# Due slots of the activation-quantisation pieces in the filler schedule of the overlapped batches

A Trainium2 kernel in Tile, reviewed for correctness before it was run.

## The reference

~~~python
import numpy as np
import jax
import jax.numpy as jnp
def _softmax(x, axis=-1):
    return jax.nn.softmax(x, axis=axis)
def _gelu(x):
    return jax.nn.gelu(x, approximate=True)
def _silu(x):
    return jax.nn.silu(x)
def _sigmoid(x):
    return jax.nn.sigmoid(x)
def _layernorm(x, axis=-1, eps=1e-05):
    m = jnp.mean(x, axis=axis, keepdims=True)
    v = jnp.var(x, axis=axis, keepdims=True)
    return (x - m) / jnp.sqrt(v + eps)
def _scatter_add(tgt, idx, src, axis=0):
    return tgt.at[idx].add(src)
def _segment_sum(src, seg, n):
    return jax.ops.segment_sum(src, seg, n)
kernel_name = 'mk_cond_seq_d1_seqx_r2_8b4419'
def setup_inputs(seed: int=0):
    np.random.seed(seed)
    _w = jnp.asarray
    def _rec_inputs():
        import jax
        import jax.numpy as jnp
        _rk = jax.random.key(seed)
        x = -0.0003929 + 0.9999 * jax.random.normal(jax.random.fold_in(_rk, 1), (4, 1024, 512), jnp.float32)
        _lenS = 1024 - jax.random.randint(jax.random.fold_in(_rk, 7), (4,), 0, max(1, 1024 // 4) + 1, jnp.int32)
        _lenS2 = 1024 - jax.random.randint(jax.random.fold_in(_rk, 8), (4,), 0, max(1, 1024 // 4) + 1, jnp.int32)
        cond_256 = -0.0209273 + 1.04763 * jax.random.normal(jax.random.fold_in(_rk, 11), (4, 128), jnp.float32)
        return (x, cond_256)
    x, cond_256 = _rec_inputs()
    def _L0_cond_setup():
        import jax, jax.numpy as jnp
        import numpy as np
        EPS = 1e-06
        def act_quant(x):
            scale = 127.0 / jnp.clip(jnp.max(jnp.abs(x), axis=-1, keepdims=True), 1e-05, None)
            return jnp.clip(jnp.round(x * scale), -128.0, 127.0) / scale
        def weight_quant(w):
            scale = 1.0 / jnp.clip(jnp.mean(jnp.abs(w)), 1e-05, None)
            return jnp.clip(jnp.round(w * scale), -1.0, 1.0) / scale
        key = jax.random.key(seed)
        k0, k1, k2, k3, k4 = jax.random.split(key, 5)
        B, S, D, FF, C = (4, 2048, 512, 2048, 128)
        return {'x': jax.random.normal(k0, (B, S, D), jnp.float32), 'cond': jax.random.normal(k1, (B, C), jnp.float32), 'norm_w': jax.random.normal(k2, (D, C), jnp.float32) * 0.02, 'up_w': jax.random.normal(k3, (2 * FF, D), jnp.float32) * 0.02, 'down_w': jax.random.normal(k4, (D, FF), jnp.float32) * 0.02}
    _L0_cond_all = _L0_cond_setup()
    _L0_cond_in = {k: v for k, v in _L0_cond_all.items() if k in ('norm_w', 'up_w', 'down_w')}
    del _L0_cond_all
    return {'x': x, 'cond_256': cond_256, 'L0_cond_norm_w': _L0_cond_in['norm_w'], 'L0_cond_up_w': _L0_cond_in['up_w'], 'L0_cond_down_w': _L0_cond_in['down_w']}
def reference(x, cond_256, L0_cond_norm_w, L0_cond_up_w, L0_cond_down_w):
    import jax
    import jax.numpy as jnp
    def _L0_cond_ref(x, cond, norm_w, up_w, down_w):
        import jax, jax.numpy as jnp
        import numpy as np
        EPS = 1e-06
        def act_quant(x):
            scale = 127.0 / jnp.clip(jnp.max(jnp.abs(x), axis=-1, keepdims=True), 1e-05, None)
            return jnp.clip(jnp.round(x * scale), -128.0, 127.0) / scale
        def weight_quant(w):
            scale = 1.0 / jnp.clip(jnp.mean(jnp.abs(w)), 1e-05, None)
            return jnp.clip(jnp.round(w * scale), -1.0, 1.0) / scale
        scale = cond @ norm_w.T + 1.0
        ms = jnp.mean(x * x, axis=-1, keepdims=True)
        h = x * (scale[:, None, :] * jax.lax.rsqrt(ms + EPS))
        u = h @ up_w.T
        val, gate = jnp.split(u, 2, axis=-1)
        h = val * jax.nn.gelu(gate, approximate=False)
        hq = h + jax.lax.stop_gradient(act_quant(h) - h)
        wq = down_w + jax.lax.stop_gradient(weight_quant(down_w) - down_w)
        y = hq @ wq.T
        return y + x
    x = _L0_cond_ref(x, cond_256, L0_cond_norm_w, L0_cond_up_w, L0_cond_down_w)
    return x
_drawn_inputs = setup_inputs
def setup_inputs(seed=0):
    import zlib
    import numpy as np
    out = dict(_drawn_inputs(seed))
    spreads = {}
    factors = {}
    for name, (base, spread) in spreads.items():
        noise = np.random.default_rng([zlib.crc32(name.encode()), seed]).standard_normal(out[name].shape)
        drawn = base * np.exp(spread * noise) if base else spread * noise
        out[name] = jnp.asarray(drawn.astype(out[name].dtype))
    for name, factor in factors.items():
        out[name] = (out[name] * factor).astype(out[name].dtype)
    return out
~~~

## The kernel before

This version passed the check below.

Parts that the change does not touch are left out, as marked.

~~~python
from contextlib import ExitStack
import concourse.bass as bass
import concourse.tile as tile
from concourse import bass_isa, mybir
from concourse.masks import make_identity
from concourse._compat import with_exitstack
F32 = mybir.dt.float32
F16 = mybir.dt.float16
BF16 = mybir.dt.bfloat16
F8 = mybir.dt.float8e4
I32 = mybir.dt.int32
AF = mybir.ActivationFunctionType
ALU = mybir.AluOpType
AX = mybir.AxisListType
PSUM = bass.MemoryType.PSUM
P = 128
EXPONENT = 0x7F800000
MAGIC = 1.5 * 2.0**23
EPS = 1e-6
W_UP = 2.0**12
X_UP = 2.0**8
C_ALL = 7
SX = {0: 0, 1: 1, 4: 2, 5: 3, 6: 4}
SY = {3: 0, 2: 1}
W_AT = {
# ... lines 26 to 38 left out
):
    nc = tc.nc
    PE, ACT, DVE, POOL, SP = nc.tensor, nc.scalar, nc.vector, nc.gpsimd, nc.sync
    B, S, D = x.shape
    C = cond.shape[1]
    FF = down_w.shape[1]
    TOK = 512
    HALF = D // 2
    NA = TOK // P
    NK = D // P
    NJ = FF // P
# ... lines 50 to 52 left out
    cpool = ctx.enter_context(tc.tile_pool(name="const", bufs=1))
    sm = ctx.enter_context(tc.tile_pool(name="small", bufs=2))
    wpool = ctx.enter_context(tc.tile_pool(name="work", bufs=2))
    psum = ctx.enter_context(tc.tile_pool(name="psum", bufs=2, space=PSUM))
    ident = cpool.tile([P, P], F32, name="ident")
    neghalf = cpool.tile([P, 4], F32, name="neghalf")
    DVE.memset(neghalf, -0.5)
    one = cpool.tile([P, 1], F32, name="one")
    DVE.memset(one, 1.0)
    ones = one.to_broadcast([P, P])
    R = cpool.tile([P, 2, NA * 2048], F32, name="R")
    M_AT = NA * C_ALL * HALF
    NSLOT = NJ + 2
    H = cpool.tile([P, NSLOT, 2, TOK], F32, name="H")
    wd = cpool.tile([P, 2, 4, NJ // 2, P], BF16, name="wd")
    wd8 = wd.bitcast(F8).rearrange("p c k j (o y) -> p c k j o y", y=2)
    SXY = cpool.tile([P, 2, 7, 2, HALF], F16, name="SXY")
# ... lines 70 to 91 left out
    XP = R[:, 0, 0:4096].bitcast(F16)
    XP = XP.rearrange("p (l k t) -> p l k t", l=2, k=NK)
# ... lines 94 to 97 left out
    def s_tile(g):
        if g >= NJ:
            return SXY[:, (g + 1) % 2]
        return S_more if g % 3 == 2 else SXY[:, g % 3]
    def h_slots(g, n=1):
        s = g % NSLOT
# ... lines 104 to 107 left out
    def bank(tag, bufs, shape=None, name=None):
        return psum.tile(shape or [P, TOK], F32, name=name or tag, tag=tag, bufs=bufs)
    def po_bank(name, shape=None):
        return bank("po", 3, shape, name)
    scT = cpool.tile([P, NK, B], F32, name="scT")
    dx = cpool.tile([P, B], F32, name="dx")
    ux = cpool.tile([P, B], F32, name="ux")
# ... lines 115 to 139 left out
    def cond_largest(b0, b1):
        v = scT[:, :, b0:b1]
        DVE.tensor_scalar(v, v, 1.0, None, ALU.add)
        mx = sm.tile([P, B], F32, name=f"mx_{b0}", tag="mx")[:, : b1 - b0]
# ... lines 144 to 151 left out
    def cond_range(pm, b0, b1):
        n = b1 - b0
        d4 = sm.tile([B, 1], F32, name=f"d4_{b0}", tag="d4")[:n]
# ... lines 155 to 157 left out
        dg = sm.tile([B, B], F32, name=f"dg_{b0}", tag="dg")[:n, :n]
# ... lines 159 to 173 left out
    def cond_load_scale(b):
        sc = wpool.tile([P, D], F32, name=f"sc_{b}", tag="sc", bufs=1)
# ... lines 176 to 179 left out
    sw = cpool.tile([P, NJ, 2], F32, name="sw")
    sg0 = sm.tile([P, NJ, 2], F32, name="sg_0", tag="sg")
    up_v = up_w.rearrange("(t j p) d -> j p t d", t=2, p=P)
    W_SLOT = {1: 12, 2: 13, 0: 14}
# ... lines 184 to 187 left out
    def wf(j):
        return H[:, 11 if j == 2 else 15 + j % 2].rearrange("p t (n f) -> p (t n) f", n=2)
    sf = H[:, 17].rearrange("p t (n f) -> p (t n) f", n=2)
    def w_load(j, ts=(1, 0)):
        for t in ts:
            SP.dma_start(out=wn(j)[:, t], in_=up_v[j][:, t])
    def w_largest(j, t0=0, t1=2):
        t = slice(t0, t1)
        am = sm.tile([P, 2], F32, name=f"wam_{j}_{t0}", tag="wam")[:, t]
        DVE.tensor_reduce(am, wn(j)[:, t], AX.X, ALU.max, apply_absolute_value=True)
        return am
    def w_factor(j, am, t0=0, t1=2):
# ... lines 200 to 202 left out
        if j not in iv:
            iv[j] = sm.tile([P, 2], F32, name=f"iv_{j}", tag="iv", bufs=3)
# ... lines 205 to 209 left out
    def w_scale(j, ts=(1, 0), eng=POOL):
        for t in ts:
            w, r = wn(j)[:, t], iv[j][:, t : t + 1]
            if eng is ACT:
                ACT.activation(w, w, AF.Copy, scale=r)
            else:
                eng.tensor_scalar(w, w, r, 1.0, ALU.mult, ALU.mult)
    def w_turn(j, banks=None, ts=(1, 0)):
# ... lines 218 to 264 left out
    CUT = 5 * 2 * HALF
# ... lines 266 to 271 left out
    wmean = cpool.tile([P, 1], F32, name="wmean")
    wsc = cpool.tile([P, 1], F32, name="wsc")
    wsum = cpool.tile([P, 2 * NK], F32, name="wsum")
    HF = FF // 2
    ND = 2 * NK
# ... lines 277 to 283 left out
    def d_sum(n):
        jk = wpool.tile([P, HF], BF16, name=f"djk_{n}", tag="gm", bufs=1)
        ACT.activation(jk, d_part(n), AF.Abs, accum_out=wsum[:, n : n + 1])
    def d_total():
        part = sm.tile([P, 1], F32, name="wpart", bufs=1)
# ... lines 289 to 295 left out
    def d_round(n):
        dn = d_part(n)
        DVE.tensor_scalar(dn, dn, wsc, 1.0, ALU.mult, ALU.min)
        DVE.tensor_scalar(dn, dn, -1.0, MAGIC, ALU.max, ALU.add)
    tn = []
    def d_put(n):
        _, u, y = d_at(n)
        if y == 0:
            tn.append(wpool.tile([P, HF], BF16, name=f"tn_{n}", tag="v"))
# ... lines 305 to 311 left out
    D_SUMS = [("T1", "B12", "B11"), ("T2", "B22", "T1"), ("T3", "B22", "B12"), ("T4", "B21", "T2")]
# ... lines 313 to 319 left out
    class Tokens:
        def __init__(self, b, a, at=None, nx_at=None):
            self.b, self.a = b, a
            if at is None:
                self.xn = wpool.tile([P, 2, D], F32, name=f"xn_{b}_{a}", tag="xn", bufs=1)
                self.xt = wpool.tile([P, 4, HALF], F32, name=f"xt_{b}_{a}", tag="xt", bufs=1)
            else:
                v = h_slots(at, 2)
                self.xn = v[:, 0]
# ... lines 329 to 332 left out
        def norm(self):
            b, a = self.b, self.a
            jk = self.xt.rearrange("p (h n) d -> p h (n d)", h=2)
            ssq = sm.tile([P, 2], F32, name=f"ssq_{b}_{a}", tag="ssq")
            self.rs = sm.tile([P, 2], F32, name=f"rs_{b}_{a}", tag="rs")
# ... lines 338 to 368 left out
        def high(self):
            if self.nx_at is None:
                self.nx = wpool.tile(
                    [P, C_ALL, 2, HALF], F16, name=f"nx_{self.b}_{self.a}", tag="nx", bufs=1
                )
            else:
                v = h_slots(self.nx_at, 2).bitcast(F16).rearrange("p s h t -> p (s h t)")
                self.nx = v[:, : C_ALL * 2 * HALF].rearrange(
# ... lines 377 to 388 left out
    TERMS = [(w, 1 - w, k) for w in (1, 0) for k in range(2)] + [(0, 0, k) for k in range(2)]
    def product(c, g, ps, start, stop):
        s = s_tile(g)[:, SX[c] if c in SX else 5 + SY[c]]
        s = s.rearrange("p w (k f) -> p w k f", k=2)
        tv = t_view(g // NJ)
# ... lines 394 to 400 left out
    def plain(j, t, h, ps):
        gate, a21, a22 = a_parts(j)
        a = [gate[:, 0], gate[:, 1]] if t else [a21, a22]
        a = [v.rearrange("p w (k f) -> p w k f", k=2) for v in a]
        terms = [(w, 1 - w, k) for k in range(NK) for w in (1, 0)]
        high = [(0, 0, k) for k in range(NK)]
        terms = high + terms if j < 2 else terms + high
        for n, (w, l, k) in enumerate(terms):
            PE.matmul(
# ... lines 410 to 413 left out
    def gains(b):
        sg[b] = sm.tile([P, NJ, 2], F32, name=f"sg_{b}", tag="sg")
# ... lines 416 to 422 left out
    def plain_half(j, h, between=nothing):
        pg = bank(*(("A", 2) if h or j == 1 else ("B", 1)), name=f"pg_{j}_{h}")
        plain(j, 1, h, pg)
        t1 = wpool.tile([P, TOK], F32, name=f"g_{j}_{h}", tag="t1")
# ... lines 427 to 431 left out
    def plain_first(between):
# ... lines 433 to 438 left out
        for n, (t, w, l, k) in enumerate(order):
            if n in between:
                between[n]()
            a = [gate[:, 0], gate[:, 1]] if t else [a21, a22]
            a = a[k // 2].rearrange("p w (k f) -> p w k f", k=2)
            PE.matmul(
# ... lines 445 to 447 left out
        t1 = wpool.tile([P, TOK], F32, name="g_0_0", tag="t1")
        ACT.activation(t1, ps[1], AF.Gelu, scale=gain(0, 1))
        DVE.scalar_tensor_tensor(h_half(0, 0), ps[0], gain(0, 0), t1, ALU.mult, ALU.mult)
    live = {}
    def slot(
        g, x=nothing, y=nothing, z=nothing, early=nothing, mid=(nothing,) * 3, late=nothing
    ):
        up = g < B * NJ
        prev = live.pop(g - 1, None)
        def first_value():
            product(5, g, cur["A"], False, True)
            cur["t2"] = wpool.tile([P, TOK], F32, name=f"t2_{g}", tag="t2")
            ACT.copy(cur["t2"], cur["A"])
        early()
        if up:
# ... lines 463 to 469 left out
            cur["v"] = wpool.tile([P, TOK], F32, name=f"v_{g}", tag="v")
# ... lines 471 to 474 left out
            cur["t1"] = wpool.tile([P, TOK], F32, name=f"t1_{g}", tag="t1")
# ... lines 476 to 501 left out
    def pair_max(b, i, h):
# ... lines 503 to 507 left out
        def largest():
            gm.append(wpool.tile([P, TOK], F32, name=f"gm_{b}_{i}_{h}", tag="gm", bufs=1))
            DVE.tensor_reduce(gm[0], v, AX.X, ALU.max, apply_absolute_value=True)
        return [largest, lambda: DVE.tensor_tensor(m, m, gm[0], ALU.max)]
    ready = sm.tile([P, 1], F32, name="ready", bufs=1)
# ... lines 513 to 515 left out
    def am_tile(b):
        return wpool.tile([P, 2 * TOK], F32, name=f"am_{b}", tag="am", bufs=1)
# ... lines 518 to 561 left out
    def down_load(b, h, a):
        xr = wpool.tile([P, D], F32, name=f"xr_{b}_{h}_{a}", tag="xr")
# ... lines 564 to 579 left out
    class Pair:
# ... lines 581 to 590 left out
        def sums(self, place2=None, place4=None):
            a11, a12, a21 = self.part(0, 0), self.part(0, 1), self.part(1, 0)
            self.s[2] = place2.bitcast(F16) if place2 is not None else self.part(0, 0, F16)
            self.s[4] = place4.bitcast(F16) if place4 is not None else self.part(0, 1, F16)
            POOL.tensor_tensor(a21, a11, a21, ALU.subtract)
            POOL.tensor_tensor(self.s[2], self.s[1], a11, ALU.subtract)
# ... lines 597 to 642 left out
    start_t = sm.tile([P, 1], F32, name="start_t", bufs=1)
    eps = sm.tile([P, 1], F32, name="eps", bufs=1)
# ... lines 645 to 654 left out
    ssq0 = sm.tile([P, 8], F32, name="ssq0", bufs=1)
    rs0 = sm.tile([P, 8], F32, name="rs0", bufs=1)
    def first_sum(n, eng=ACT):
        v, j, a = X0[:, n], junk[:, n % 4], ssq0[:, n : n + 1]
        if eng is ACT:
            ACT.activation(j, v, AF.Square, accum_out=a)
        else:
            eng.scalar_tensor_tensor(j, v, 1.0, v, ALU.mult, ALU.mult, accum_out=a)
    def rsqrt_start(t, y):
        z = sm.tile([P, NA], F32, name="newton", bufs=1)
# ... lines 665 to 670 left out
    def first_scale(n, eng):
        r = rs0[:, n : n + 1]
        if eng is ACT:
            ACT.activation(X0[:, n], X0[:, n], AF.Copy, scale=r)
        else:
            eng.tensor_scalar(X0[:, n], X0[:, n], r, 1.0, ALU.mult, ALU.mult)
    def first_turn(n, pts):
# ... lines 678 to 743 left out
    D_LOAD = {0: (4, 5), 1: (6, 7), 2: (0, 1), 3: (2, 3)}
    D_SUM = {1: (4, 5), 2: (6, 7), 3: (0, 1), 4: (2, 3)}
    D_ROUND = {5 + n: n for n in range(ND)}
    TOKENS = {6: 0, 8: 1, 10: 2, 12: 3}
    PAIRS = {
        3: [(0, 0), (0, 1)], 4: [(1, 0), (1, 1)], 6: [(2, 0)], 7: [(2, 1)],
        14: [(3, 0), (3, 1), (4, 0), (4, 1)], 15: [(5, 0), (5, 1), (6, 0), (6, 1)],
    }
    toks = {}
    def first_batch(j, sc):
        if j + 4 < NJ:
            w_load(j + 4)
        for n in D_LOAD.get(j, ()):
            d_load(n)
        if j in TOKENS:
            t = toks[j] = toks[j + 1] = Tokens(1, TOKENS[j])
            t.load()
        if j - 2 in TOKENS:
            toks[j - 2].turn()
        t = toks.get(j)
        odd = t is not None and j not in TOKENS
        if j + 1 < NJ:
            s_sums(j + 1)
        if odd:
            t.sums()
        if j + 3 < NJ:
            w_range(j + 3)
            w_gain(j + 3)
            w_scale(j + 3)
        if j == 5:
            part = d_total()
        plain_half(j, 0)
        if j == 3:
            pd = cond_spread(dg, 1, B, "po")
            cond_undo(pd, 1, B)
            cond_rows()
        pairs = PAIRS.get(j, ())
        for i, h in pairs[:2]:
            for f in pair_max(0, i, h):
                f()
        if j + 1 < NJ:
            s_high(j + 1)
            s_low(j + 1, POOL)
            s_spill(j + 1)
        if j + 2 < NJ:
            w_turn(j + 2)
            w_high(j + 2)
            w_evac(j + 2)
            w_low(j + 2)
        plain_half(j, 1)
        if j == 5:
            d_mean(part)
        for i, h in pairs[2:]:
            for f in pair_max(0, i, h):
                f()
        if t and not odd:
            t.norm()
        if t and not odd:
            t.scale(sc)
        for n in D_SUM.get(j, ()):
            d_sum(n)
        if j - 1 in D_ROUND:
            d_put(D_ROUND[j - 1])
        if odd:
            t.high()
            t.low(DVE)
        if j in D_ROUND:
            d_round(D_ROUND[j])
        if j in (NJ - 3, NJ - 1):
            s_load_x(NJ + (j - NJ + 3) // 2)
            s_load_y(NJ + (j - NJ + 3) // 2)
    def second_slot():
        w_turn(1)
        w_high(1)
        w_low(1, (1,))
        w_range(2)
        w_gain(2)
        w_scale(2)
        w_low(1, (0,))
    def third_slot():
        w_turn(2)
        w_high(2)
        w_low(2)
        w_evac(2)
        first_scale(4, ACT)
        first_scale(5, DVE)
        first_scale(6, ACT)
        first_scale(7, DVE)
    def other_half():
        ptx = [po_bank(f"ptx_1_{k}") for k in range(3)] + [bank("A", 2, name="ptx_1_3")]
        for n in range(NA, 2 * NA):
            first_turn(n, ptx)
        for k in range(NK):
            first_high(1, k, ptx[k])
            first_low(1, k, ptx[k])
    def s_all(j):
        s_high(j)
        s_low(j, POOL)
        s_spill(j)
    plain_first({6: second_part, 16: second_slot})
    w_load(3)
    w_evac(0)
    w_evac(1)
    first_sum(4)
    first_sum(5)
    first_sum(6, DVE)
    first_sum(7, DVE)
    rsqrt(ssq0[:, 4:8], rs0[:, 4:8])
    plain_half(1, 0, third_slot)
    w_load(4)
    s_sums(0)
    w_range(3)
    w_gain(3)
    plain_half(2, 0, other_half)
    w_load(5)
    w_scale(3)
    s_all(0)
    s_sums(1)
    for n in D_LOAD[0] + D_LOAD[1]:
        d_load(n)
    cond_scale_rest()
    mx = cond_largest(1, B)
    plain_half(0, 1)
    w_range(4)
    w_gain(4)
    w_scale(4)
    s_all(1)
    s_sums(2)
    w_turn(3)
    w_high(3)
    w_evac(3)
    w_low(3)
    pm = cond_over(mx, 1, B, "po")
    plain_half(1, 1)
    w_load(6)
    for n in D_LOAD[2]:
        d_load(n)
    w_range(5)
    w_gain(5)
    dg = cond_range(pm, 1, B)
    w_scale(5)
    s_all(2)
    s_sums(3)
    for n in D_SUM[1]:
        d_sum(n)
    w_turn(4)
    w_high(4)
    w_evac(4)
    w_low(4)
    plain_half(2, 1)
    s_all(3)
    for n in D_SUM[2]:
        d_sum(n)
    for j in range(3, NJ):
        if j == 5:
            sc = cond_load_scale(1)
        if j == 6:
            cond_bring(1, sc)
        first_batch(j, sc if j >= 5 else None)
    PIECES = [
        (0, 0), (0, 1), (1, 0), (1, 1), (2, 0), (3, 0), (4, 0), (5, 0), (6, 0), (2, 1), (7, 0),
        (3, 1), (4, 1), (5, 1), (6, 1), (7, 1),
    ]
    BY_VECTOR = {(0, 0), (0, 1), (1, 0), (4, 0), (6, 0), (7, 0), (7, 1)}
    DOWN = {10: 0, 11: 1, 12: 2, 13: 3}
    SLOT_US = 9.07
    PAIR_US = 6.05 - 1.0
    OWN_US = 3.0
    class Filler:
        def __init__(self):
            self.items = []
        def add(self, slot, cost, f, due=None):
            self.items.append((slot, cost, f, due))
        def run(self, now, budget):
            n = 0
            while n < len(self.items):
                slot, cost, f, due = self.items[n]
                assert due is None or now <= due, (now, due)
                if slot > now or (cost > budget and due != now):
                    n += 1
                    if slot <= now:
                        break
                    continue
                del self.items[n]
                budget -= cost
                f(now)
            return budget
    AFTER = {"x": "y", "y": "z"}
    def after(now, n=1):
        j, p = now
        for _ in range(n):
            j, p = (j, AFTER[p]) if p in AFTER else (j + 1, "x")
        return j, p
    def add_pair(dve, act, b, i, h, at, then=None):
        steps = pair_max(b, i, h)
        for n, f in enumerate(steps):
            def go(now, f=f, last=n == len(steps) - 1):
                f()
                if last and then:
                    then(now)
            dve.add(at, 1.25 if n == 0 else 0.72, go)
    def add_pieces(dve, act, b, s, pieces, at):
        for i, h in pieces:
            slot = min(2 * i + 2, 6 if h == 0 else 8)
            def go(now, i=i, h=h, slot=slot):
                quant_scale(b, i, h, s)
                if (i, h) in BY_VECTOR:
                    quant_round(b, i, h)
                else:
                    act.add(after(now), 1.05, lambda now: quant_up(b, i, h), (slot, "y"))
                    act.add(after(now), 1.05, lambda now: quant_down(b, i, h), (slot, "y"))
            cost = 1.29 + (0.8 if (i, h) in BY_VECTOR else 0)
            dve.add(at, cost, go, (slot, "z" if (i, h) in BY_VECTOR else "x"))
    def old_places(a):
        if a == 0:
            v = wpool.tile([P, 2, D], F32, name="sq_0", tag="xn", bufs=1)
            u = wpool.tile([P, 4, HALF], F32, name="sr_0", tag="xt", bufs=1)
            return v[:, 0], v[:, 1], u.rearrange("p n d -> p (n d)")[:, :D]
        if a == 1:
            v = wpool.tile([P, C_ALL, 2, HALF], F16, name="sq_1", tag="nx", bufs=1)
            v = v.rearrange("p c l d -> p (c l d)").bitcast(F32)
            return [v[:, n * D : (n + 1) * D] for n in range(3)]
        v = h_slots(B * NJ, 2).rearrange("p s h t -> p (s h) t")
        return [v[:, n] for n in range(3)]
    state = {}
    for b in range(1, B):
        dve, act = Filler(), Filler()
        gains(b)
        am = am_tile(b - 1)
        dq = state[b - 1] = sm.tile([P, 2 * NA], F32, name=f"dq_{b}", tag="dq")
        last_pair = NJ // 2 - 1
        for h in range(2):
            add_pair(
                dve, act, b - 1, last_pair, h, (0, "xz"[h]),
                lambda now, h=h: token_max(b - 1, h, am),
            )
        for h in range(2):
            for cost, f in token_scale(h, am):
                dve.add((1, "x"), cost, lambda now, f=f: f())
        add_pieces(dve, act, b - 1, am, PIECES, (2, "x"))
        for i in range(NJ // 2 - 1):
            for h in range(2):
                add_pair(dve, act, b, i, h, (2 * i + 3, "x"))
        steps = {}
        pairs = {}
        if b + 1 < B:
            sc = cond_load_scale(b + 1)
            bring = lambda b=b, sc=sc: cond_bring(b + 1, sc)
            steps[1, "z"] = [(bring, (0.4, 0))]
            p0 = b * NJ + 12
            plan = [
                (None, p0, ((6, "z"), (7, "x"), (7, "y"), (9, "y"), (10, "x"), (10, "z"))),
                (p0 + 4, None, ((9, "y"), (10, "x"), (10, "y"), (11, "y"), (12, "x"), (12, "x"))),
                (None, None, ((10, "y"), (11, "x"), (11, "y"), (13, "x"), (13, "y"), (13, "z"))),
                (p0 + 2, p0 + 4, ((9, "z"), (12, "x"), (12, "y"), (14, "x"), (14, "y"), (14, "z"))),
            ]
            for a, (at, nx_at, places) in enumerate(plan):
                def make(a=a, at=at, nx_at=nx_at, b=b):
                    toks[a] = Tokens(b + 1, a, at, nx_at)
                    toks[a].load()
                fs = [
                    make,
                    lambda a=a: toks[a].norm(),
                    lambda a=a, sc=sc: toks[a].scale(sc),
                    lambda a=a: toks[a].high(),
                    lambda a=a: toks[a].low(DVE),
                    lambda a=a: toks[a].turn(),
                ]
                costs = ((0, 0), (0, 1.6), (0, 1.5), (0, 2.1), (2.6, 0), (0, 0))
                for place, f, c in zip(places, fs, costs):
                    steps.setdefault(place, []).append((f, c))
        for j in range(NJ):
            g = b * NJ + j
            down = b + 1 < B and j in DOWN
            if down:
                pair, a = pairs[j], DOWN[j]
                xrs = [down_load(b - 1, h, a) for h in range(2)]
            left = SLOT_US + PAIR_US * down - OWN_US + 0.4
            mine = {p: [sum(c[e] for _, c in steps.get((j, p), ())) for e in range(2)] for p in "xyz"}
            left -= sum(mine[p][0] for p in "xyz")
            act_left = {"x": 2.7, "y": 2.2 if down else 1.1, "z": 0}
            def run(p):
                nonlocal left
                for f, _ in steps.get((j, p), ()):
                    f()
                if p == "x":
                    cap = min(left, 3.9 - mine["x"][0] - (0 if down else mine["y"][0]))
                    left -= cap - dve.run((j, p), cap)
                elif p == "z":
                    left = dve.run((j, p), left)
                if p != "z":
                    act.run((j, p), act_left[p] - mine[p][1])
            def early():
                if down:
                    pair.first([po_bank(f"po_{b}_{a}_{n}") for n in range(3)])
                    pair.sums()
                if b + 1 < B and j + 1 in DOWN:
                    pairs[j + 1] = Pair(b - 1, DOWN[j + 1])
                    pairs[j + 1].sum1(h_slots(g + 1)[:, 0, 0])
            mid = [nothing] * 3
            if down:
                mid = [lambda: pair.third(xrs, dq), pair.fourth, pair.fifth]
            def late():
                if b == 1 and j + 1 == min(DOWN):
                    for n in range(3):
                        PE.matmul(
                            po_bank(f"po_set_{n}").rearrange("p (a t) -> p a t", t=P),
                            s_tile(g)[:, 0, 0, :P], t_view(b)[:, :, 0, 0, 0, :],
                            start=True, stop=True,
                        )
            if b == 1 and 3 <= j < 3 + len(D_SUMS):
                d_sums(j - 3)
            if b + 1 == B and 9 <= j < 12:
                pairs[j] = Pair(b - 1, j - 9)
                places = old_places(j - 9)
                pairs[j].sum1(places[0])
                pairs[j].sums(*places[1:])
            if j == 4:
                token_turn(b - 1, am)
            if j == 5:
                bring_dq = token_undo(b - 1, dq)
            if j == 6:
                bring_dq()
            if j == NJ - 1:
                get_ready()
            elif b == 1 and j == 0:
                get_ready()
            slot(g, lambda: run("x"), lambda: run("y"), lambda: run("z"), early, mid, late)
            if g + 2 < B * NJ and (g + 2 >= NJ + 2):
                s_load_x(g + 2)
            if g + 1 < B * NJ and (g + 1 >= NJ + 2):
                s_load_y(g + 1)
        assert not act.items and not dve.items, (b, dve.items, act.items)
    b = B - 1
    am = am_tile(b)
    dq = sm.tile([P, 2 * NA], F32, name="dq_end", tag="dq")
    last = NJ // 2 - 1
    XO = SXY.rearrange("p s c w f -> p (s c w f)").bitcast(F32)
    OLD_AT = {(0, 1): 1792, (1, 1): 2304, (0, 2): 2816, (1, 2): 0, (0, 3): 512}
    old_x = {}
    def old_load(h, a):
        if (h, a) in OLD_AT:
            at = OLD_AT[h, a]
            xr = XO[:, at : at + D]
            SP.dma_start(out=xr, in_=xf[rows_of(b - 1, h, a), :])
        else:
            xr = down_load(b - 1, h, a)
        old_x[h, a] = xr
    old = [pairs[9 + a] for a in range(3)]
    def old_banks(a):
        if a % 2 == 0:
            return [po_bank(f"po_{b}_{a}_{n}") for n in range(3)]
        return [bank(t, 1 if t == "B" else 2, name=f"po_{b}_{a}_{t}") for t in "BAE"]
    def old_first(a):
        old[a].first(old_banks(a))
    def old_third(a):
        old[a].third([old_x[h, a] for h in range(2)], state[b - 1])
    for at in ((0, 0), (1, 0), (0, 1), (1, 1), (0, 2)):
        old_load(*at)
    old_first(0)
    def half_max(h):
        for f in pair_max(b, last, h):
            f()
        token_max(b, h, am)
    def first_half():
        half_max(0)
        old_third(0)
        old_first(1)
        old[0].fourth()
        old_third(1)
        old[0].fifth()
    slot(B * NJ, x=first_half, z=lambda: half_max(1))
    def half_steps(h):
        for _, f in token_scale(h, am):
            yield f
        for i in range(NJ // 2):
            yield lambda i=i: quant_scale(b, i, h, am)
            if i % 3 == 2:
                yield lambda i=i: quant_round(b, i, h)
            else:
                def rounds(i=i):
                    quant_up(b, i, h)
                    quant_down(b, i, h)
                yield rounds
    XR = R[:, (b - 1) % 2, 0 : 2 * NA * D].rearrange("p (n d) -> p n d", d=D)
    def last_loads():
        for n in range(2 * NA):
            SP.dma_start(out=XR[:, n], in_=xf[rows_of(b, n // NA, n % NA), :])
    work = list(half_steps(0))
    work.insert(5, lambda: token_turn(b, am, 0, 1))
    for at in ((1, 2), (0, 3)):
        old_load(*at)
    old_load(1, 3)
    old_first(2)
    old[1].fourth()
    for f in work[:7]:
        f()
    old_third(2)
    old[1].fifth()
    last_loads()
    pos = [bank("AE"[h], 2, name=f"po_{b}_3_{h}") for h in range(2)]
    down_mm(b - 1, 0, 3, pos[0], range(NJ))
    for f in work[7:12]:
        f()
# ... lines 1148 to 1158 left out
    for h in range(2):
        bring_dq = token_undo(b, dq, h, h + 1)
        if h == 0:
            pos = [po_bank(f"po_end_0_{a}") for a in range(3)] + [bank("E", 2, name="po_end_0_3")]
        else:
            pos = [bank(t, 1 if t == "B" else 2, name=f"po_end_1_{n}") for n, t in enumerate("ABEA")]
        ys = [2] * (NA - 1) + [1 if h else 2]
        cut = NJ - 4
        for j in range(0, cut, 2):
# ... lines 1168 to 1184 left out
_INS = ["x", "cond_256", "L0_cond_norm_w", "L0_cond_up_w", "L0_cond_down_w"]
_OUTS = [((4, 1024, 512), "float32")]
def kernel(**inputs):
# ... lines 1188 to 1194 left out
    for name in _INS:
        a = _np.ascontiguousarray(inputs[name])
        arrays[f"in_{name}_dram"] = a
        args.append(nc.dram_tensor(f"in_{name}_dram", a.shape, _mybir.dt.from_np(a.dtype), kind="ExternalInput").ap())
    for i, (shape, dtype) in enumerate(_OUTS):
        dt = _mybir.dt.from_np(_np.dtype(dtype))
        args.append(nc.dram_tensor(f"out_{i}_dram", shape, dt, kind="ExternalOutput").ap())
# ... lines 1202 to 1207 left out
~~~

## The change

While batch `b` runs its up projections, the fillers quantise the hidden values of batch `b-1` in sixteen pieces, which must be ready for the down projection in the slots of `DOWN`. The change replaces the fixed caps of 6 and 8 on a piece's due slot with one cap derived from `DOWN`, namely the slot before the first down projection. The `2 * i + 2` term still protects the H slots that the new batch reuses. The later due slots give the fillers more freedom to spread Vector and Scalar work.

~~~diff
--- before.py
+++ after.py
@@ -943,9 +943,9 @@
                     then(now)
             dve.add(at, 1.25 if n == 0 else 0.72, go)
     def add_pieces(dve, act, b, s, pieces, at):
         for i, h in pieces:
-            slot = min(2 * i + 2, 6 if h == 0 else 8)
+            slot = min(2 * i + 2, min(DOWN) - 1)
             def go(now, i=i, h=h, slot=slot):
                 quant_scale(b, i, h, s)
                 if (i, h) in BY_VECTOR:
                     quant_round(b, i, h)
~~~

## The check

The check is the build for the chip, then a run in the instruction-level simulator with its race detector on. The run must end, and the outputs must be finite and agree with the reference within bounds. The ways it can end:

A. it passes
B. a data race: two accesses to the same memory (SBUF, PSUM or DRAM) that nothing orders, a PSUM bank conflict among them
C. a semaphore race: a wait that different increments can meet, or an increment or clear that is not ordered with a wait and can change what the wait sees
D. deadlock or hang: instructions wait on each other for ever, whether the build finds the cycle, the simulator stops, or the run times out
E. NaN or inf turns up in an output or on the way
F. wrong values: finite, but they differ from the reference by more than the check allows
G. a read of memory that was never written or still holds another tile's data, or an access out of bounds
H. the build refuses the kernel: no space, an operand or instruction that the hardware rules do not allow, or a check of the builder such as low-precision accumulation
I. the chip stops the program with an error

## The review, before the run

**What the due slot protects.** The cap becomes `min(DOWN) - 1` = 9.
- - H ring reuse: pair `i` of batch `b-1` is overwritten by the tiles 18 later, the first of them tile `j = 2i+2`. `2 * i + 2` still covers this for i = 0..3.
- The assert `now <= due`: later due slots do not trip it.
- The consumers of the codes: this is the doubtful place.

**First consumer.** For b = 1, 2, `early()` in slot 9 runs `pairs[j + 1].sum1(h_slots(g + 1)[:, 0, 0])`, because `j + 1 in DOWN`. `slot` calls `early()` before `x`, `y` and `z`. For b = 3, `pairs[j].sum1(places[0])` runs at j = 9 before `slot(...)` is called.

`sums` forms `s[2] = s[1] - a11` and `a21 = a11 - a21`. That is the Winograd pattern, so `sum1` (its body is not shown) should be a21 + a22, which is all of the h = 1 codes of token block 0. Those codes must therefore be written by the end of slot 8, which the old cap for h = 1 guaranteed. A piece due at (9, x/y/z) is traced after the read. Tile then orders it as a write after a read.

**Does the budget finish them anyway? DVE side.** `left` = 9.07 - 3.0 + 0.4 = 6.47, and the x cap is 3.9. Assume `token_scale` is finished in slot 1.
- Slot 2: (0,0), (0,1), (1,0).
- Slot 3: (1,1), (2,0), (3,0) cost 3.87 in x; (4,0) in z.
- Slot 4: (5,0), (6,0); (2,1) in z.
- Slot 5: (7,0), (3,1); (4,1), (5,1) in z.
- Slot 6 x: (6,1), (7,1). All DVE parts are done.

**ACT side.** There are nine pieces, each two items of 1.05. `act_left` of 2.7 and 1.1 admits two items in x and one in y.
- 3y: (1,1) up.
- Slot 4: (1,1) down, (2,0) up and down.
- Slot 5: (3,0) up and down, (5,0) up.
- Slot 6: (5,0) down, (2,1) up and down.
- Slot 7, b = 1, 2: `norm` takes 1.6 and `scale` 1.5, so only (3,1) up runs.
- Slot 8: (3,1) down, (4,1) up; then (4,1) down in y.

Four items remain: up and down of (5,1) and (6,1). Under the old cap they were due at (8,"y"), and `due != now` being false forced them out over budget. With due (9,"y"), `Filler.run` breaks instead. (5,1) then runs in (9,x), and (6,1) is forced in (9,y). For b = 3, with no token steps, three items per slot still leave both items of (6,1) for slot 9. A delay from `token_scale` does not make this earlier.

**What `sum1` then reads.** The codes of batch `b-1` evidently live in `R[:, (b-1) % 2]`, 2048 words per token block. `XR` reusing that buffer in the tail agrees. For b = 1, block 0 still holds `XP[:, 0]`, the fp16 high parts of batch 0. They are written and belong to the same `R` tile, so no unwritten-memory or stale-slot check should fire.

`part(0, 0, F16)` suggests that codes default to BF16. The high parts carry `X_UP` = 2^8, so bits near 0x5C00 read as bf16 are about 2^57. `s[2]` and `s[4]` are F16 and overflow to inf at 65504. Products of inf with ternary weights that are zero give NaN in PSUM, then in the output rows of block 0. If the codes were F16, the result would be finite garbage instead.

**Checked and found safe.**
- `high` at (9,y) writes the pair 5 slots; (5,1) was read in (9,x).
- `Tokens` a=1 at (9,y) loads over pair 7, done in slot 6.
- `Tokens` a=3 at (9,z) loads over pair 6, after (6,1) in (9,y).
- - The scratch `h_slots(g + 1)[:, 0, 0]` is the h = 0 half of the first tile of pair 4, done by slot 4.
- - Blocks 1 to 3 are read from slot 10 on, after every piece.
- No semaphore, PSUM bank, shape or allocation changes, and the end-of-batch assert on empty fillers holds.

**Least trusted place:** (5,1) and (6,1) on ACT against `sum1` at the head of slot 9.

Chances: A 4, B 1, C 0, D 1, E 60, F 30, G 3, H 1, I 0.

Forecast: E.

## The result

The version produced NaN or inf.

~~~text
NonfiniteError: R_72 has 63917 nonfinite elements, 48.764801025390625%
~~~

## The repair

A later version passed the same check. Against the failing version:

~~~diff
--- before.py
+++ after.py
@@ -1031,50 +1031,54 @@
                     left -= cap - dve.run((j, p), cap)
                 elif p == "z":
                     left = dve.run((j, p), left)
                 if p != "z":
                     act.run((j, p), act_left[p] - mine[p][1])
             def early():
                 if down:
                     pair.first([po_bank(f"po_{b}_{a}_{n}") for n in range(3)])
                     pair.sums()
-                if b + 1 < B and j + 1 in DOWN:
+                    next_pair()
+            def next_pair():
+                if j + 1 in DOWN:
                     pairs[j + 1] = Pair(b - 1, DOWN[j + 1])
                     pairs[j + 1].sum1(h_slots(g + 1)[:, 0, 0])
             mid = [nothing] * 3
             if down:
                 mid = [lambda: pair.third(xrs, dq), pair.fourth, pair.fifth]
             def late():
                 if b == 1 and j + 1 == min(DOWN):
                     for n in range(3):
                         PE.matmul(
                             po_bank(f"po_set_{n}").rearrange("p (a t) -> p a t", t=P),
                             s_tile(g)[:, 0, 0, :P], t_view(b)[:, :, 0, 0, 0, :],
                             start=True, stop=True,
                         )
             if b == 1 and 3 <= j < 3 + len(D_SUMS):
                 d_sums(j - 3)
-            if b + 1 == B and 9 <= j < 12:
-                pairs[j] = Pair(b - 1, j - 9)
-                places = old_places(j - 9)
-                pairs[j].sum1(places[0])
-                pairs[j].sums(*places[1:])
+            if b + 1 == B and j in DOWN and DOWN[j] < 3:
+                pairs[DOWN[j]] = Pair(b - 1, DOWN[j])
+                places = old_places(DOWN[j])
+                pairs[DOWN[j]].sum1(places[0])
+                pairs[DOWN[j]].sums(*places[1:])
             if j == 4:
                 token_turn(b - 1, am)
             if j == 5:
                 bring_dq = token_undo(b - 1, dq)
             if j == 6:
                 bring_dq()
             if j == NJ - 1:
                 get_ready()
             elif b == 1 and j == 0:
                 get_ready()
             slot(g, lambda: run("x"), lambda: run("y"), lambda: run("z"), early, mid, late)
+            if b + 1 < B and j + 1 == min(DOWN):
+                next_pair()
             if g + 2 < B * NJ and (g + 2 >= NJ + 2):
                 s_load_x(g + 2)
             if g + 1 < B * NJ and (g + 1 >= NJ + 2):
                 s_load_y(g + 1)
         assert not act.items and not dve.items, (b, dve.items, act.items)
     b = B - 1
     am = am_tile(b)
     dq = sm.tile([P, 2 * NA], F32, name="dq_end", tag="dq")
     last = NJ // 2 - 1
@@ -1083,19 +1087,19 @@
     old_x = {}
     def old_load(h, a):
         if (h, a) in OLD_AT:
             at = OLD_AT[h, a]
             xr = XO[:, at : at + D]
             SP.dma_start(out=xr, in_=xf[rows_of(b - 1, h, a), :])
         else:
             xr = down_load(b - 1, h, a)
         old_x[h, a] = xr
-    old = [pairs[9 + a] for a in range(3)]
+    old = [pairs[a] for a in range(3)]
     def old_banks(a):
         if a % 2 == 0:
             return [po_bank(f"po_{b}_{a}_{n}") for n in range(3)]
         return [bank(t, 1 if t == "B" else 2, name=f"po_{b}_{a}_{t}") for t in "BAE"]
     def old_first(a):
         old[a].first(old_banks(a))
     def old_third(a):
         old[a].third([old_x[h, a] for h in range(2)], state[b - 1])
     for at in ((0, 0), (1, 0), (0, 1), (1, 1), (0, 2)):
~~~

## Why

**The fault.** The change lets quantisation pieces finish in the same slot as the first reader of their codes, after that reader. The due slot becomes `slot = min(2 * i + 2, min(DOWN) - 1)`. With `DOWN = {10: 0, 11: 1, 12: 2, 13: 3}` the cap is 9. Scalar items are due at `(slot, "y")`, so items of pairs `i >= 4` may run as late as (9, "y").

The first reader was not moved. For b = 1 and 2, `early()` of slot 9 runs `pairs[j + 1].sum1(h_slots(g + 1)[:, 0, 0])`, and `slot` calls `early()` before `x` and `y`.

**What is still open in slot 9, b = 1.** Counted through the fillers, with `token_scale` taken as done in slot 1:
- Slot 7 admits only (3,1) up, because `norm` (1.6) and `scale` (1.5) use the Scalar allowance.
- Slot 8 runs (3,1) down, (4,1) up and (4,1) down.
- Up and down of (5,1) and (6,1) run in slot 9. The old cap forced them at (8, "y").

So `sum1` is traced before four items that finish the codes of value tiles 10 to 13. Tile orders the later writes after the read. The race detector therefore has nothing to report, and `R` had been written earlier, so no unwritten-memory check fires.

**The message.** 63917 at 48.7648 % gives 131072 elements, which is 128 × 1024. One quarter of a token block is 8 value tiles × 128 tokens, or 1024 columns. Two unfinished pieces are 4 of the 8 tiles, at most 65536 elements or 50 %. The run reports 97.5 % of those.

`sums` then computes `POOL.tensor_tensor(self.s[2], self.s[1], a11, ALU.subtract)` into `self.part(0, 0, F16)`, which evidently lies in `R`. If the stale bits are fp16 high parts read as bf16, any magnitude from 7.5 up becomes 65536 or more and overflows F16. With unit-scale tokens times `X_UP` = 2^8, about 2.3 % of values lie below 7.5. The run left 1619 of 65536 finite, or 2.5 %. The numbers are close, though the bodies of `part`, `sum1` and `first_high` are left out.

**The repair.** It cures the order and leaves the later due slots in place.
- `next_pair()` in `early()` now runs only under `if down:`, so slot 9 no longer reads there.
- `if b + 1 < B and j + 1 == min(DOWN): next_pair()` stands after `slot(g, ...)`. The first sum is traced after every filler of slot 9.
- `if b + 1 == B and j in DOWN and DOWN[j] < 3:` moves the same read for b = 3 from j = 9, 10, 11 to 10, 11, 12. By the count, (6,1) would still have been open at j = 9 there. That the b = 3 path fails alone is not run.
- The keys `pairs[DOWN[j]]` and `old = [pairs[a] for a in range(3)]` are bookkeeping for that move. Dropping `b + 1 < B` from the inner condition changes nothing, since `down` and the outer call already contain it.

Restoring the old caps would also give back the passing version.

**Not settled.** `R_72` is not tied to an instruction. `s[4]` probably inherits the same infinities, so the count alone does not separate it from `s[2]`, although `s[2]` is the first result in the printed lines to use `s[1]`. The message names no batch. b = 1 is the first in code order to reach this state.

## On a chip

Yes: the read is ordered before the writes, so a chip would also sum stale bits in place of four tiles of codes, and block 0's down projection would be wrong. This rests on the code's order and the count above, not on a run; that the chip's F16 conversion gives infinity as the simulator's does is not shown.

## The review in hindsight

The review named the cause and the letter. The deciding step was to look for the consumer of the deadline and place it inside slot 9: "A piece due at (9, x/y/z) is traced after the read." It then counted the Scalar allowance slot by slot and found exactly (5,1) and (6,1) open. That matches the reported share, since two pieces are half of a 1024-column part.

The step to E came from the dtypes: "`s[2]` and `s[4]` are F16 and overflow to inf at 65504." The message names `R`, where those F16 results are stored, so the run stopped there, ahead of the NaN in PSUM that the review also expected.

The 30 given to F came from the open question whether the codes are BF16. The review already took the explicit dtype in `part(0, 0, F16)` as a sign of BF16 codes. It could have added that sums of three codes of up to 127 exceed the integers that bf16 holds exactly, which gives F16 a reason there.

## What to carry to other kernels

When a deadline in a hand-made schedule is relaxed, find the first reader of the data in code order and check it against the last point the new deadline allows, including which part of the slot each one runs in. A framework that derives dependencies from traced order turns a producer traced too late into a legal write after read, so a race detector does not report it. Count the budget to see whether work really slides to the new limit, and look at what the buffer held before: old bits read under another dtype can overflow a narrower result.
